# A change to a kernel

A Trainium2 kernel in raw Bass. Each change is traced through the code before it is run; then its result is given, and at the end why.

## The kernel

This version passes the check below. Parts that the changes do not touch are left out, as marked.

~~~python
import concourse.bass as bass
from concourse import mybir
from contextlib import ExitStack
def gnn_then_selected_lstm(
    nc: bass.Bass,
    x: bass.AP,
    src_main: bass.AP,
    src_tail: bass.AP,
    dst_main: bass.AP,
    dst_tail: bass.AP,
    ew_main: bass.AP,
    ew_tail: bass.AP,
    scalars: bass.AP,
    w_ih: bass.AP,
    w_hh: bass.AP,
    b_ih: bass.AP,
    b_hh: bass.AP,
    w_sel_state: bass.AP,
    w_sel_x: bass.AP,
    out: bass.AP,
):
    f32, f16, i32, u32 = mybir.dt.float32, mybir.dt.float16, mybir.dt.int32, mybir.dt.uint32
    ALU, ACT, AX = mybir.AluOpType, mybir.ActivationFunctionType, mybir.AxisListType
    P = 128
    N, D = x.shape
    RT = -(-N // P)
    NP = RT * P
    LAST = N - (RT - 1) * P
    KC = D // P
    S = w_sel_x.shape[2]
    G = 4
    SUB = D // P
    EC = src_main.shape[1]
    ET = src_tail.shape[0]
    ECP = -(-(EC + 1) // 2) * 2
    NN = NP * NP
    CW = NN // P + 1
    ITERS = 10
    COLS = [(c, min(512, NP - c)) for c in range(0, NP, 512)]
    TB = 250
    SG = S * G
    CHUNKS = (N // TB - 1) * SG
    TG = 25
    NBLK = N // TG
    EPS = 1e-5
    WARM = 5
    A, B = 11, 13
    GATE_SCALE = float(2 ** (A + B + 1))
    WB = 4
    WIT = S * KC * 2 // WB
    adj = [nc.dram_tensor(f"adjacency_{b}", (P * CW,), f32, kind="Internal").ap() for b in range(2)]
    gx_dram = nc.dram_tensor("gate_inputs", (SG, P, N, SUB), f32, kind="Internal").ap()
    lx_dram = nc.dram_tensor("logit_inputs", (NP, S), f32, kind="Internal").ap()
    pick_dram = nc.dram_tensor("guessed_sets", (NP,), i32, kind="Internal").ap()
    x1_dram = nc.dram_tensor("x1_rows", (NP, D), f32, kind="Internal").ap()
    ctx = ExitStack()
    with ctx:
        def sb(name, shape, dt, where=ctx):
            return where.enter_context(nc.sbuf_tensor(name, shape, dt))
        def sem(name):
            return ctx.enter_context(nc.semaphore(name))
        ident = sb("ident", [P, P], f32)
        ones = sb("ones", [P, P], f32)
        xT = sb("xT", [P, KC, NP], f32)
        scal = sb("scal", [1, 3 + S], f32)
        scal_b = sb("scal_b", [P, 3 + S], f32)
        ab = sb("ab", [P, 4], f32)
        stats = sb("stats", [P, RT, 6], f32)
        mv = sb("mv", [P, RT, 2], f32)
# ... lines 70 to 83 left out
        with ExitStack() as graph:
            X = sb("X", [P, RT, D], f32, graph)
            O0 = sb("O0", [P, RT, D], f32, graph)
            O1 = sb("O1", [P, RT, D], f32, graph)
            Adj = sb("Adj", [P, RT, NP], f32, graph)
            Adj1 = sb("Adj1", [P, CW], f32, graph)
            sim = sb("sim", [P, 2, NP], f32, graph)
            not_ident = sb("not_ident", [P, P], f32, graph)
            below = sb("below", [P, P], f32, graph)
            src_i = sb("src_i", [P, ECP], i32, graph)
            dst_i = sb("dst_i", [P, ECP], i32, graph)
            src_f = sb("src_f", [P, ECP], f32, graph)
            dst_f = sb("dst_f", [P, ECP], f32, graph)
            ew = sb("ew", [P, ECP], f32, graph)
            key = sb("key", [P, ECP], f32, graph)
            to_dump = sb("to_dump", [P, ECP], f32, graph)
            dump_i = sb("dump_i", [P, 1], i32, graph)
            dump_f = sb("dump_f", [P, 1], f32, graph)
            kdiag = sb("kdiag", [P, 2, P], f32, graph)
            same = sb("same", [P, 2, P], f32, graph)
            junk = sb("junk", [P, 2, P], f32, graph)
            earlier = sb("earlier", [P, 2], f32, graph)
            shift = sb("shift", [P, 2], f32, graph)
            total = sb("total", [P, 2, 1], f32, graph)
            where_ = sb("where_", [P, 2, 1], u32, graph)
            sumsq = sb("sumsq", [P, RT], f32, graph)
            den = sb("den", [P, RT], f32, graph)
            adn = sb("adn", [P, RT], f32, graph)
            bdn = sb("bdn", [P, RT], f32, graph)
        XB = Adj1[:, 0:RT * D].rearrange("p (t d) -> p t d", t=RT)
        WH = sb("WH", [P, S * KC, 2, 4, D], f16)
        with ExitStack() as project:
            wst = sb("wst", [P, WB, 2, D], f32, project)
            wih = sb("wih", [P, G, KC, D], f32, project)
            gstage = sb("gstage", [P, 2, TB, SUB], f32, project)
        gateT = sb("gateT", [P, G * SUB, 33], f32)
        gates = sb("gates", [P, G * SUB], f32)
        acts = sb("acts", [P, G * SUB + SUB], f32)
        cprod = sb("cprod", [P, 2 * SUB], f32)
        osig = sb("osig", [P, SUB], f32)
        tanc = sb("tanc", [P, SUB], f32)
        hfull = sb("hfull", [P, SUB], f32)
        hparts = sb("hparts", [P, SUB, 17], f16)
        lprod = sb("lprod", [P, S, 2 * SUB + 1], f32)
        lpart = sb("lpart", [P, S], f32)
        lmax = sb("lmax", [1, 1], f32)
        lmark = sb("lmark", [1, S], f32)
        pick = sb("pick", [1, 1], i32)
# ... lines 132 to 134 left out
        gx_next = sb("gx_next", [P, 2, TB, SUB], f32)
        lx_row = sb("lx_row", [1, NP, S], f32)
        pick_row = sb("pick_row", [1, NP], i32)
        x1_t = wih_next[:, 0:2, :, :].rearrange("p b k n -> p b (k n)")
        out_t = wih_next[:, 2:4, :, :].rearrange("p b k n -> p b (k n)")
        ps = ctx.enter_context(nc.psum_tensor("ps", [P, 8, 512], f32))
        gate_ps = ps[:, 0, :]
        logit_ps = ps[0:1, 1, 0:S]
        seal_ps = ps[0:1, 2, 0:1]
        unit_ps = ps[:, 3, 0:TB]
        x_in = sem("x_in")
        square_ready = sem("square_ready")
# ... lines 147 to 162 left out
        kd_ready = [sem(f"kd_ready{b}") for b in range(2)]
        kr_ready = [sem(f"kr_ready{b}") for b in range(2)]
        same_ready = [sem(f"same_ready{b}") for b in range(2)]
        earlier_ready = [sem(f"earlier_ready{b}") for b in range(2)]
        shift_ready = [sem(f"shift_ready{b}") for b in range(2)]
        total_mm = [sem(f"total_mm{b}") for b in range(2)]
        edge_out = [sem(f"edge_out{b}") for b in range(2)]
        places_ready = [sem(f"places_ready{b}") for b in range(2)]
        prop_ready = sem("prop_ready")
        scattered = [sem(f"scattered{b}") for b in range(2)]
        adj_in = sem("adj_in")
        adj_sum = sem("adj_sum")
        sim_mm = sem("sim_mm")
        sim_masked = sem("sim_masked")
        sim_exp = sem("sim_exp")
        adj_ready = sem("adj_ready")
        deg_mm = sem("deg_mm")
        prop_mm = sem("prop_mm")
        o_part = sem("o_part")
        o_ready = sem("o_ready")
        x1_ready = sem("x1_ready")
        x1_out = sem("x1_out")
        y_ready = sem("y_ready")
        lx_mm = sem("lx_mm")
        lx_ready = sem("lx_ready")
        lx_out = sem("lx_out")
        graph_free = sem("graph_free")
        wih_in = [sem(f"wih_in{g}") for g in range(G)]
        proj_mm = sem("proj_mm")
        proj_out = sem("proj_out")
        gx_stored = sem("gx_stored")
        whh_in = [sem(f"whh_in{b}") for b in range(WB)]
        whh_scaled = [sem(f"whh_scaled{b}") for b in range(WB)]
        whh_high = [sem(f"whh_high{b}") for b in range(WB)]
        whh_low = [sem(f"whh_low{b}") for b in range(WB)]
        wih_next_in = sem("wih_next_in")
        unit_mm = sem("unit_mm")
        unit_out = sem("unit_out")
# ... lines 201 to 230 left out
        EIT = ECP // 2
        NCH = len(COLS)
        TQ = [(q, min(4, RT - q)) for q in range(0, RT, 4)]
        NTQ = KC * len(TQ)
        block = ctx.enter_context(nc.Block())
        @block.sync
        def _(sp):
# ... lines 238 to 241 left out
            for b in range(2):
                sp.dma_start(adj[b].rearrange("(p n) -> p n", p=P), Adj1[:, :]).then_inc(adj_zeroed, 16)
            for b in range(2):
                sp.wait_ge(scattered[b], 16 * EIT)
            sp.dma_start(Adj[:, :, :], adj[0][0:NN].rearrange("(t p n) -> p t n", p=P, n=NP)).then_inc(adj_in, 16)
            sp.dma_start(Adj1[:, 0:RT * NP].rearrange("p (t n) -> p t n", t=RT),
                         adj[1][0:NN].rearrange("(t p n) -> p t n", p=P, n=NP)).then_inc(adj_in, 16)
            sp.wait_ge(x1_ready, 1)
            sp.dma_start(x1_dram.rearrange("(t p) d -> p t d", p=P), X[:, :, :]).then_inc(x1_out, 16)
# ... lines 251 to 257 left out
            def store(s, g):
                taken = sp.snap(s * (G * SUB) + (g * SUB + SUB + 8))
                landed = sp.snap(s * (16 * G) + (16 * g + 32))
                chunk = sp.snap(s * G + g)
                sp.wait_ge(proj_out, taken)
                sp.sem_inc(stage_seen, 1)
                sp.wait_ge(gx_stored, landed)
                sp.dma_start(gx_dram[bass.ds(chunk, 1), :, 0:TB, :].rearrange("a p t c -> p (a t c)"),
                             gstage[:, g % 2, :, :].rearrange("p t c -> p (t c)")).then_inc(gx_stored, 16)
# ... lines 267 to 284 left out
            def load_unit(c, u):
                sp.dma_start(wih_next[:, bass.ds(u, 1), :, :].rearrange("p a k n -> p (a k) n"),
                             w_units[:, bass.ds(c % SG, 1), :, bass.ds(u, 1), :].rearrange("p a k u n -> p (a k) (u n)")
                             ).then_inc(wih_next_in, 16)
            def store_chunk(c):
                sp.wait_ge(unit_out, sp.snap(c * SUB + (SUB + 1)))
                sp.wait_ge(gx_stored, sp.snap(c * 16 + 16 * (SG + 2)))
                sp.dma_start(gx_dram[bass.ds(c % SG, 1), :, bass.ds((c // SG) * TB + TB, TB), :].rearrange("a p t c -> p (a t c)"),
                             gx_next[:, bass.ds(c % 2, 1), :, :].rearrange("p a t c -> p (a t c)")).then_inc(gx_stored, 16)
# ... lines 294 to 315 left out
        def _(pool):
            pool.wait_ge(consts, 1)
            pool.affine_select(out=below[:, :], in_=ones[:, :], compare_op=ALU.is_gt, fill=0.0, base=0,
                               pattern=[[-1, P]], channel_multiplier=1).then_inc(masks, 1)
            pool.affine_select(out=not_ident[:, :], in_=ones[:, :], compare_op=ALU.not_equal, fill=0.0, base=0,
                               pattern=[[-1, P]], channel_multiplier=1).then_inc(masks, 1)
            pool.wait_ge(consts, 2)
            pool.affine_select(out=ident[:, :], in_=ident[:, :], compare_op=ALU.not_equal, fill=1.0, base=0,
                               pattern=[[-1, P]], channel_multiplier=1).then_inc(masks, 1)
            pool.iota(dump_i[:, :], pattern=[[0, 1]], base=NN, channel_multiplier=1).then_inc(masks, 1)
            last_word = pool.alloc_register("last_word")
            pool.reg_mov(last_word, P * CW - 1)
            pool.wait_ge(adj_zeroed, 32)
            for b in range(2):
                pool.sem_inc(places_free[b], 1)
            with pool.Fori(0, EIT) as i:
                n = pool.snap(i + 1)
                n16 = pool.snap(i * 16 + 16)
                for b in range(2):
                    pool.wait_ge(places_ready[b], n)
                    pool.wait_ge(edge_out[b], n)
                    pool.sem_inc(scatter_seen, 1)
                    pool.indirect_dma_start(
                        out=adj[b].rearrange("(n a) -> n a", a=1),
                        out_offset=bass.IndirectOffsetOnAxis(ap=where_[:, b, :], axis=0),
                        in_=total[:, b, :], in_offset=None, compute_op=ALU.add,
                        bounds_check=last_word, oob_is_err=True).then_inc(scattered[b], 16)
                for b in range(2):
                    pool.wait_ge(scattered[b], n16)
                    pool.sem_inc(places_free[b], 1)
            for b in range(WB):
                pool.sem_inc(whh_low[b], 1)
            with pool.Fori(0, WIT) as i:
                n = pool.snap(i + 1)
                for b in range(WB):
                    j = 2 * (b % 2)
                    chunk = bass.ds(i * (WB // 2) + b // 2, 1)
                    pool.wait_ge(whh_high[b], n)
                    pool.tensor_tensor(WH[:, chunk, 1, j:j + 2, :].rearrange("p a j n -> p (a j n)"),
                                       wst[:, b, :, :].rearrange("p j n -> p (j n)"),
                                       WH[:, chunk, 0, j:j + 2, :].rearrange("p a j n -> p (a j n)"),
                                       ALU.subtract).then_inc(whh_low[b], 1)
            pool.wait_ge(rows_in, 32)
            pool.wait_ge(lx_ready, 2)
            pool.tensor_copy(lprod[0:1, :, 2 * SUB], lx_row[0:1, 0, :]).then_inc(lx0_set, 1)
            def side_steps(t, n, n2):
                pool.wait_ge(lpart_ready, n)
                pool.tensor_copy(lprod[0:1, :, 2 * SUB:2 * SUB + 1].rearrange("a s c -> a (s c)"),
                                 lx_row[0:1, bass.ds(t + 1, 1), :].rearrange("a t s -> a (t s)")).then_inc(lx_next, 1)
                pool.wait_ge(h_full, n2)
                pool.tensor_copy(hist[:, :, bass.ds(t, 1)].rearrange("p s t -> p (s t)"), hfull[:, :]).then_inc(hist_free, 1)
            with pool.Fori(0, N) as t:
                side_steps(t, pool.snap(t + 1), pool.snap(t * 2 + 2))
        @block.scalar
        def _(act):
            chain = [0]
            def link(ins):
                chain[0] += 1
                ins.then_inc(a, 1)
                act.wait_ge(a, chain[0])
# ... lines 376 to 384 left out
            act.wait_ge(scal_mm, 2)
            act.activation(ab[:, 0:2], scal_b[:, 0:2], ACT.Exp).then_inc(ab_ready, 1)
            act.activation(ab[:, 2:3], scal_b[:, 2:3], ACT.Exp, scale=-2.0).then_inc(ab_ready, 1)
            def take_root(n):
                act.wait_ge(square_ready, n)
                act.activation(root[:, :], square[:, :], ACT.Sqrt).then_inc(root_ready, 1)
            take_root(1)
            take_root(2)
            def evacuate_transposes(first):
                for k in range(KC):
                    for q, (r0, m) in enumerate(TQ):
                        i = first + k * len(TQ) + q
                        act.wait_ge(trans_mm, i + 1)
                        act.activation(xT[:, k, r0 * P:(r0 + m) * P], ps[:, i % 8, 0:m * P], ACT.Copy).then_inc(trans_out, 1)
            evacuate_transposes(0)
            act.wait_ge(ab_ready, 3)
            for r in range(RT):
                for c, (c0, m) in enumerate(COLS):
                    act.wait_ge(sim_mm, NCH * r + c + 1)
                    if c0 <= r * P < c0 + m:
                        act.wait_ge(sim_masked, r + 1)
                    if r >= 2:
                        act.wait_ge(adj_ready, r - 1)
                    act.activation(sim[:, r % 2, c0:c0 + m], ps[:, 2 + 3 * (r % 2) + c, 0:m], ACT.Exp,
                                   scale=ab[:, 3:4]).then_inc(sim_exp, 1)
            take_root(3)
            evacuate_transposes(NTQ)
            act.wait_ge(x1_out, 16)
            act.wait_ge(graph_free, 1)
            w_v = w_hh.rearrange("p (c b n) -> p c b n", c=S * KC, b=2)
            def load_half(i, b):
                act.wait_ge(whh_low[b], act.snap(i + 1))
                act.dma_start(wst[:, b, :, :].rearrange("p j n -> p (j n)"),
                              w_v[:, bass.ds(i * (WB // 2) + b // 2, 1), b % 2, :].rearrange("p a n -> p (a n)")).then_inc(whh_in[b], 16)
            def split_halves(i, more):
                for b in range(WB):
                    j = 2 * (b % 2)
                    if b + 2 < WB:
                        load_half(i, b + 2)
                    elif more:
                        load_half(act.snap(i + 1), b + 2 - WB)
                    act.wait_ge(whh_in[b], act.snap(i * 16 + 16))
                    act.activation(wst[:, b, :, 0:3 * P], wst[:, b, :, 0:3 * P], ACT.Copy, scale=float(2 ** (A - 1))).then_inc(whh_scaled[b], 1)
                    act.activation(wst[:, b, :, 3 * P:D], wst[:, b, :, 3 * P:D], ACT.Copy, scale=float(2 ** A)).then_inc(whh_scaled[b], 1)
                    act.wait_ge(whh_scaled[b], act.snap(i * 2 + 2))
                    act.activation(WH[:, bass.ds(i * (WB // 2) + b // 2, 1), 0, j:j + 2, :].rearrange("p a j n -> p (a j n)"),
                                   wst[:, b, :, :].rearrange("p j n -> p (j n)"), ACT.Copy).then_inc(whh_high[b], 1)
            for b in range(2):
                load_half(act.snap(0), b)
            with act.Fori(0, WIT - 1) as i:
                split_halves(i, True)
            split_halves(act.snap(WIT - 1), False)
            act.activation(root[:, :], square[:, :], ACT.Tanh)
            def act_block(i, b, stored):
                act.wait_ge(gblk_in[b], act.snap(i * 16 + 16))
                with act.Fori(0, TG) as tl:
                    n = act.snap(i * (2 * TG) + tl + (b * TG + 1))
                    act.wait_ge(pick_ready, n)
                    act.sem_inc(pick_seen, 1)
                    r = act.value_load(pick[0:1, 0:1], min_val=1, max_val=S)
                    act.activation(gateT[:, :, 32:33].rearrange("p (g c) a -> p g (c a)", g=G),
                                   gblk[:, b, bass.ds(r * G - G, G), bass.ds(tl, 1), :].rearrange("p s t c -> p s (t c)"),
                                   ACT.Copy).then_inc(gx_set, 1)
                    act.wait_ge(gates_ready, n)
                    act.activation(acts[:, 0:G * SUB], gates[:, :], ACT.Tanh, scale=1.0 / GATE_SCALE).then_inc(acts_ready, 1)
# ... lines 450 to 473 left out
        def _(dve):
            chain = [0]
            def link(ins):
                chain[0] += 1
                ins.then_inc(v, 1)
                dve.wait_ge(v, chain[0])
            dve.memset(X[:, RT - 1, :], 0.0).then_inc(zero_set, 1)
            dve.memset(Adj1[:, :], 0.0).then_inc(zero_set, 1)
            dve.memset(ones[:, :], 1.0).then_inc(consts, 1)
            dve.memset(ident[:, :], 0.0).then_inc(consts, 1)
            dve.memset(src_i[:, :], 0)
            dve.memset(dst_i[:, :], 0)
# ... lines 486 to 488 left out
            dve.wait_ge(scal_mm, 1)
            dve.tensor_copy(scal_b[:, :], ps[:, 7, 0:3 + S]).then_inc(scal_mm, 1)
            dve.wait_ge(ab_ready, 2)
            dve.tensor_scalar(ab[:, 3:4], ab[:, 2:3], 0.25, None, ALU.mult).then_inc(ab_ready, 1)
            roots = [0]
            def inverse_root(to):
                roots[0] += 1
                dve.sem_inc(square_ready, 1)
                dve.wait_ge(root_ready, roots[0])
                link(dve.reciprocal(to[:, :], root[:, :]))
                link(dve.tensor_tensor(newton[:, :], to[:, :], to[:, :], ALU.mult))
                link(dve.tensor_tensor(newton[:, :], newton[:, :], square[:, :], ALU.mult))
                link(dve.tensor_scalar(newton[:, :], newton[:, :], -0.5, 1.5, ALU.mult, ALU.add))
                link(dve.tensor_tensor(to[:, :], to[:, :], newton[:, :], ALU.mult))
            def layernorm_stats():
                for r in range(RT):
                    dve.bn_stats(stats[:, r, :], X[:, r, :]).then_inc(v, 1)
                    chain[0] += 1
                dve.wait_ge(v, chain[0])
                for r in range(RT):
                    dve.bn_aggr(mv[:, r, :], stats[:, r, :]).then_inc(v, 1)
                    chain[0] += 1
                dve.wait_ge(v, chain[0])
                link(dve.tensor_scalar(square[:, :], mv[:, :, 1], EPS, None, ALU.add))
                inverse_root(rstd)
# ... lines 514 to 521 left out
            for r in range(RT):
                dve.tensor_scalar(O1[:, r, :], O0[:, r, :], sumsq[:, r:r + 1], None, ALU.mult).then_inc(xn_ready, 1)
            dve.wait_ge(masks, 4)
            link(dve.tensor_copy(dump_f[:, :], dump_i[:, :]))
# ... lines 526 to 535 left out
            with dve.Fori(0, EIT) as i:
# ... lines 537 to 539 left out
                for b in range(2):
                    dve.tensor_scalar(kdiag[:, b, :], ident[:, :], kcol[b], None, ALU.mult).then_inc(kd_ready[b], 1)
                for b in range(2):
                    dve.wait_ge(kr_ready[b], n)
                    dve.tensor_scalar(same[:, b, :], ps[:, 2 * b, 0:P], kcol[b], None, ALU.is_equal).then_inc(same_ready[b], 1)
                    dve.scalar_tensor_tensor(out=junk[:, b, :], in0=ps[:, 2 * b, 0:P], scalar=kcol[b], in1=below[:, :],
                                             op0=ALU.is_equal, op1=ALU.mult, accum_out=earlier[:, b:b + 1]).then_inc(earlier_ready[b], 1)
                for b in range(2):
                    dve.wait_ge(earlier_ready[b], n)
                    dve.scalar_tensor_tensor(out=shift[:, b:b + 1], in0=earlier[:, b:b + 1], scalar=1.0, in1=dcol[b],
                                             op0=ALU.min, op1=ALU.mult).then_inc(shift_ready[b], 1)
                for b in range(2):
                    dve.wait_ge(shift_ready[b], n)
                    dve.wait_ge(places_free[b], n)
                    dve.tensor_tensor(where_[:, b, :], shift[:, b:b + 1], kcol[b], ALU.add).then_inc(places_ready[b], 1)
                    dve.wait_ge(total_mm[b], n)
                    dve.tensor_copy(total[:, b, :], ps[:, 2 * b + 1, 0:1]).then_inc(edge_out[b], 1)
            dve.wait_ge(adj_in, 32)
            for r in range(RT):
                dve.tensor_tensor(Adj[:, r, :], Adj[:, r, :], Adj1[:, r * NP:(r + 1) * NP], ALU.add).then_inc(adj_sum, 1)
            for r in range(RT):
                c = r // 4
                q = r * P - COLS[c][0]
                dve.wait_ge(sim_mm, NCH * r + c + 1)
                blk = ps[:, 2 + 3 * (r % 2) + c, q:q + P]
                dve.tensor_tensor(blk, blk, not_ident[:, :], ALU.mult).then_inc(sim_masked, 1)
                dve.wait_ge(adj_sum, r + 1)
                dve.wait_ge(sim_exp, NCH * (r + 1))
                dve.tensor_tensor(Adj[:, r, :], Adj[:, r, :], sim[:, r % 2, :], ALU.mult).then_inc(adj_ready, 1)
            dve.wait_ge(deg_mm, 1)
            link(dve.tensor_scalar(den[:, :], ps[:, 0, 0:RT], ab[:, 0:1], ab[:, 1:2], ALU.mult, ALU.add))
            link(dve.tensor_scalar(den[:, :], den[:, :], ab[:, 0:1], None, ALU.add))
            link(dve.reciprocal(den[:, :], den[:, :]))
            link(dve.tensor_scalar(adn[:, :], den[:, :], ab[:, 0:1], None, ALU.mult))
            link(dve.tensor_scalar(bdn[:, :], den[:, :], ab[:, 1:2], None, ALU.mult))
            for r in range(RT):
                link(dve.tensor_scalar(XB[:, r, :], O0[:, r, :], bdn[:, r:r + 1], None, ALU.mult))
            dve.sem_inc(prop_ready, 1)
            with dve.Fori(0, ITERS // 2) as i:
                for half, (old, new) in enumerate(((O0, O1), (O1, O0))):
                    for r in range(RT):
                        dve.scalar_tensor_tensor(out=new[:, r, :], in0=old[:, r, :], scalar=adn[:, r:r + 1], in1=XB[:, r, :],
                                                 op0=ALU.mult, op1=ALU.add).then_inc(o_part, 1)
                    for r in range(RT):
                        n = dve.snap(i * (2 * RT) + (half * RT + r + 1))
                        dve.wait_ge(o_part, n)
                        dve.wait_ge(prop_mm, n)
                        dve.scalar_tensor_tensor(out=new[:, r, :], in0=ps[:, r % 8, :], scalar=adn[:, r:r + 1], in1=new[:, r, :],
                                                 op0=ALU.mult, op1=ALU.add).then_inc(o_ready, 1)
                    dve.wait_ge(o_ready, n)
            dve.wait_ge(o_ready, ITERS * RT)
            for r in range(RT):
                link(dve.tensor_tensor(X[:, r, :], X[:, r, :], O0[:, r, :], ALU.add))
            dve.sem_inc(x1_ready, 1)
            layernorm_stats()
            for r in range(RT):
                dve.tensor_scalar(O1[:, r, :], X[:, r, :], mv[:, r, 0:1], rstd[:, r:r + 1], ALU.subtract, ALU.mult).then_inc(y_ready, 1)
            dve.wait_ge(small_in, 16 * 5)
            dve.wait_ge(lx_mm, 1)
            bsel = scal_b[:, 3:3 + S].rearrange("p (a s) -> p a s", a=1).broadcast_to([P, RT, S])
            link(dve.tensor_tensor(lx_t[:, :, :], ps[:, 0, 0:RT * S].rearrange("p (t s) -> p t s", s=S), bsel, ALU.add))
            link(dve.memset(lx_t[0:1, 0, :], 0.0))
            link(dve.memset(lx_t[0:1, 0, 0:1], 1.0))
            link(dve.tensor_reduce(lx_m[:, :], lx_t[:, :, :], AX.X, ALU.max))
            link(dve.tensor_tensor(lx_w[:, :, :], lx_t[:, :, :], lx_m[:, :].rearrange("p (t a) -> p t a", a=1).broadcast_to([P, RT, S]), ALU.is_ge))
            link(dve.tensor_tensor(lx_w[:, :, :], lx_w[:, :, :], ramp[:, :].rearrange("p (a s) -> p a s", a=1).broadcast_to([P, RT, S]), ALU.mult))
            dve.tensor_reduce(pick_t[:, :], lx_w[:, :, :], AX.X, ALU.max).then_inc(lx_ready, 1)
            link(dve.tensor_tensor(biases[:, :], biases[:, :], bias2[:, :], ALU.add))
            bv = biases[:, :].rearrange("p (s g c) -> p s g c", s=S, g=G)
            link(dve.tensor_scalar(bv[:, :, 0:3, :], bv[:, :, 0:3, :], GATE_SCALE / 2, None, ALU.mult))
            link(dve.tensor_scalar(bv[:, :, 3:4, :], bv[:, :, 3:4, :], GATE_SCALE, None, ALU.mult))
            link(dve.tensor_scalar(wsel[:, :, 0:SUB], wsel[:, :, 0:SUB], 0.5, None, ALU.mult))
            link(dve.tensor_scalar(wsel[:, :, SUB:2 * SUB], wsel[:, :, SUB:2 * SUB], float(2.0 ** -(B + 1)), None, ALU.mult))
            gv = gscale[:, :].rearrange("p (s g c) -> p s g c", s=S, g=G)
            link(dve.memset(gv[:, :, 0:3, :], GATE_SCALE / 2))
# ... lines 615 to 618 left out
            dve.sem_inc(gx_stored, 32)
            with dve.Fori(0, S) as s:
                for c in range(G * SUB):
                    if c % SUB == 0:
                        dve.wait_ge(gx_stored, dve.snap(s * (16 * G) + 16 * (c // SUB + 1)))
                    dve.wait_ge(proj_mm, dve.snap(s * (G * SUB) + (c + 1)))
                    dve.tensor_scalar(gstage[:, c // SUB % 2, :, c % SUB], ps[:, c % 8, 0:TB], GATE_SCALE if c // SUB == 3 else GATE_SCALE / 2,
                                      biases[:, bass.ds(s * (G * SUB) + c, 1)], ALU.mult, ALU.add).then_inc(proj_out, 1)
            for b in range(WB):
                dve.wait_ge(whh_low[b], WIT + 1)
# ... lines 629 to 638 left out
            dve.wait_ge(lx0_set, 1)
            dve.tensor_reduce(lpart[:, :], lprod[:, :, :], AX.X, ALU.add).then_inc(lpart_ready, 1)
            def choose(n):
                dve.wait_ge(logits_mm, n)
                dve.tensor_reduce(lmax[:, :], logit_ps, AX.X, ALU.max).then_inc(lmax_ready, 1)
                dve.wait_ge(lmax_ready, n)
                dve.scalar_tensor_tensor(out=lmark[:, :], in0=logit_ps, scalar=lmax[:, 0:1], in1=ramp[0:1, :],
                                         op0=ALU.is_ge, op1=ALU.mult).then_inc(lmark_ready, 1)
                dve.wait_ge(lmark_ready, n)
                dve.tensor_reduce(pick[:, :], lmark[:, :], AX.X, ALU.max).then_inc(pick_ready, 1)
            def cell(n, n2):
# ... lines 650 to 652 left out
                dve.wait_ge(gx_set, n)
                dve.tensor_reduce(gates[:, :], gateT[:, :, 0:33:16], AX.X, ALU.add).then_inc(gates_ready, 1)
                dve.wait_ge(acts_ready, n)
                dve.scalar_tensor_tensor(out=cprod[:, :], in0=acts[:, 0:2 * SUB], scalar=1.0, in1=acts[:, 3 * SUB:5 * SUB],
                                         op0=ALU.add, op1=ALU.mult).then_inc(cprod_ready, 1)
                dve.tensor_scalar(osig[:, :], acts[:, 2 * SUB:3 * SUB], 1.0, float(2 ** B), ALU.add, ALU.mult).then_inc(osig_ready, 1)
                dve.wait_ge(cprod_ready, n)
                dve.scalar_tensor_tensor(out=acts[:, 4 * SUB:5 * SUB], in0=cprod[:, SUB:2 * SUB], scalar=0.5, in1=cprod[:, 0:SUB],
                                         op0=ALU.mult, op1=ALU.add).then_inc(c_ready, 1)
                dve.wait_ge(osig_ready, n)
                dve.wait_ge(lx_next, n)
# ... lines 664 to 670 left out
                dve.wait_ge(h_full, n2)
                dve.tensor_tensor(hparts[:, :, 16], hfull[:, :], hparts[:, :, 0], ALU.subtract).then_inc(h_ready, 1)
            def logit_parts(n):
                dve.wait_ge(lprod_c, n)
                dve.tensor_tensor(lprod[:, :, SUB:2 * SUB], hfull[:, :].rearrange("p (a c) -> p a c", a=1).broadcast_to([P, S, SUB]),
                                  wsel[:, :, SUB:2 * SUB], ALU.mult).then_inc(lprod_h, 1)
                dve.wait_ge(lprod_h, n)
                dve.tensor_reduce(lpart[:, :], lprod[:, :, :], AX.X, ALU.add).then_inc(lpart_ready, 1)
            choose(1)
            dve.sem_inc(unit_out, 1)
            def step(t):
                n = dve.snap(t + 1)
                cell(n, dve.snap(t * 2 + 2))
                logit_parts(n)
                choose(dve.snap(t + 2))
                return n
            with dve.Fori(0, CHUNKS) as c:
                with dve.Fori(0, SUB) as u:
# ... lines 689 to 692 left out
                    dve.tensor_scalar(gx_next[:, bass.ds(c % 2, 1), :, bass.ds(u, 1)].rearrange("p a t c -> p (a t c)"), unit_ps,
                                      gscale[:, bass.ds(column, 1)], biases[:, bass.ds(column, 1)],
                                      ALU.mult, ALU.add).then_inc(unit_out, 1)
            with dve.Fori(CHUNKS * SUB, N - 1) as t:
                step(t)
            cell(N, 2 * N)
            for t in range(RT):
# ... lines 700 to 707 left out
                for s in range(SUB):
                    dve.scalar_tensor_tensor(out=out_v[:, s, :, :],
                                             in0=ps[0:rows, 2 + b, s * P:(s + 1) * P].rearrange("p (j q) -> p j q", j=4),
                                             scalar=float(2.0 ** -(B + 1)), in1=x1_v[:, s, :, :],
                                             op0=ALU.mult, op1=ALU.add).then_inc(out_sum, 1)
        @block.tensor
        def _(pe):
            pe.wait_ge(consts, 1)
            pe.wait_ge(small_in, 16 * 5)
            nc.tensor.matmul(ps[:, 7, 0:3 + S], ones[0:1, :], scal[0:1, :], start=True, stop=True).then_inc(scal_mm, 1)
            pe.wait_ge(masks, 4)
            pe.wait_ge(scal_mm, 2)
            def transposes(src, first, ready, want):
                for k in range(KC):
                    for q, (r0, m) in enumerate(TQ):
                        i = first + k * len(TQ) + q
                        if i >= 8:
                            pe.wait_ge(trans_out, i - 7)
                        for r in range(r0, r0 + m):
                            if k == 0:
                                pe.wait_ge(ready, r + 1)
                            last = nc.tensor.transpose(ps[:, i % 8, (r - r0) * P:(r - r0 + 1) * P],
                                                       src[:, r, k * P:(k + 1) * P], ident[:, :])
                        last.then_inc(trans_mm, 1)
            transposes(O1, 0, xn_ready, 0)
            pe.wait_ge(trans_out, NTQ)
            with pe.Fori(0, EIT) as i:
                n = pe.snap(i + 1)
                for b in range(2):
                    pe.wait_ge(kd_ready[b], n)
                    nc.tensor.matmul(ps[:, 2 * b, 0:P], ones[:, :], kdiag[:, b, :], start=True, stop=True).then_inc(kr_ready[b], 1)
                for b in range(2):
                    pe.wait_ge(same_ready[b], n)
                    nc.tensor.matmul(ps[:, 2 * b + 1, 0:1], same[:, b, :], ew[:, bass.ds(i * 2 + b, 1)],
                                     start=True, stop=True).then_inc(total_mm[b], 1)
            pe.wait_ge(edge_out[0], EIT)
            pe.wait_ge(edge_out[1], EIT)
            for r in range(RT):
                for c, (c0, m) in enumerate(COLS):
                    if r >= 2:
                        pe.wait_ge(sim_exp, NCH * (r - 2) + c + 1)
                    for k in range(KC):
                        last = nc.tensor.matmul(ps[:, 2 + 3 * (r % 2) + c, 0:m], xT[:, k, r * P:(r + 1) * P],
                                                xT[:, k, c0:c0 + m], start=(k == 0), stop=(k == KC - 1))
                    last.then_inc(sim_mm, 1)
            pe.wait_ge(adj_ready, RT)
            for r in range(RT):
                for c in range(RT):
                    last = nc.tensor.matmul(ps[:, 0, r:r + 1], Adj[:, c, r * P:(r + 1) * P], ones[:, 0:1],
                                            start=(c == 0), stop=(c == RT - 1))
            last.then_inc(deg_mm, 1)
            pe.wait_ge(prop_ready, 1)
            with pe.Fori(0, ITERS // 2) as i:
                for half, old in enumerate((O0, O1)):
                    if half == 1:
                        pe.wait_ge(o_ready, pe.snap(i * (2 * RT) + RT))
                    for r in range(RT):
                        if r >= 8:
                            pe.wait_ge(o_ready, pe.snap(i * (2 * RT) + (half * RT + r - 7)))
                        for c in range(RT):
                            last = nc.tensor.matmul(ps[:, r % 8, :], Adj[:, c, r * P:(r + 1) * P], old[:, c, :],
                                                    start=(c == 0), stop=(c == RT - 1))
                        last.then_inc(prop_mm, 1)
                pe.wait_ge(o_ready, pe.snap(i * (2 * RT) + 2 * RT))
            transposes(O1, NTQ, y_ready, 0)
            pe.wait_ge(trans_out, 2 * NTQ)
            pe.sem_inc(graph_free, 1)
            for t in range(RT):
                for k in range(KC):
                    last = nc.tensor.matmul(ps[:, 0, t * S:(t + 1) * S], xT[:, k, t * P:(t + 1) * P], wselx[:, k, :],
                                            start=(k == 0), stop=(k == KC - 1))
            last.then_inc(lx_mm, 1)
            pe.wait_ge(lx_ready, 1)
            with pe.Fori(0, S) as s:
                n16 = pe.snap(s * 16 + 16)
                for g in range(G):
                    pe.wait_ge(wih_in[g], n16)
                    for u in range(SUB):
                        c = g * SUB + u
                        pe.wait_ge(proj_out, pe.snap(s * (G * SUB) + (c + 1)))
                        for k in range(KC):
                            last = nc.tensor.matmul(ps[:, c % 8, 0:TB], wih[:, g, k, u * P:(u + 1) * P],
                                                    xT[:, k, 0:TB], start=(k == 0), stop=(k == KC - 1))
                        last.then_inc(proj_mm, 1)
            for b in range(WB):
                pe.wait_ge(whh_low[b], WIT + 1)
            def products(s, n, first):
                if first:
                    pe.wait_ge(h_ready, n)
                for k in range(KC):
                    for part in range(2):
                        if first and k == 1 and part == 0:
                            pe.wait_ge(lpart_ready, n)
                            nc.tensor.matmul(logit_ps, ones[:, 0:1], lpart[:, :], start=True, stop=True).then_inc(logits_mm, 1)
                        for j in range(4):
                            nc.tensor.matmul(gate_ps[32 * j:32 * j + 17, :], hparts[:, k, :], WH[:, s * KC + k, part, j, :],
                                             start=(k == 0 and part == 0), stop=(k == KC - 1 and part == 1),
                                             tile_position=(0, 32 * j))
            def products_of(chosen, n, first):
                with pe.If_lt(chosen, 3):
                    with pe.If_lt(chosen, 2):
                        products(3, n, first)
                    with pe.Else():
                        products(2, n, first)
                with pe.Else():
                    with pe.If_lt(chosen, 4):
                        products(1, n, first)
                    with pe.Else():
                        products(0, n, first)
# ... lines 817 to 821 left out
            def step(t, n):
                pe.reg_load(guess, pick_row[0:1, bass.ds(t, 1)])
                products_of(guess, n, True)
                pe.wait_ge(pick_ready, n)
                pe.sem_inc(pick_seen, 1)
                pe.reg_load(chosen, pick[0:1, 0:1])
                with pe.If_ne(chosen, guess):
                    products_of(chosen, n, False)
                nc.tensor.matmul(seal_ps, hparts[:, 0, 0:1], hparts[:, 0, 0:1], start=True, stop=True).then_inc(gates_mm, 1)
            def unit(c, u, n, w_in):
                pe.wait_ge(wih_next_in, w_in)
                pe.wait_ge(unit_out, n)
                for k in range(KC):
                    last = nc.tensor.matmul(unit_ps, wih_next[:, u, k, :], xT[:, k, bass.ds((c // SG) * TB + TB, TB)],
                                            start=(k == 0), stop=(k == KC - 1))
                last.then_inc(unit_mm, 1)
            with pe.Fori(0, CHUNKS) as c:
                with pe.Fori(0, SUB) as u:
# ... lines 840 to 859 left out
            for t in range(RT):
# ... lines 861 to 863 left out
                for s in range(SUB):
                    last = nc.tensor.transpose(ps[0:rows, 2 + t % 2, s * P:(s + 1) * P], hist[:, s, t * P:t * P + rows], ident[:, :])
                last.then_inc(out_mm, 1)
def kernel(**inputs):
    import numpy as np
# ... lines 869 to 872 left out
    P, D, S = 128, get["x"].shape[1], get["L0_ffn_W_ih"].shape[0]
# ... lines 874 to 876 left out
    def cut(a):
        return a[:main].reshape(P, main // P), a[main:].reshape(edges - main, 1)
    def by_unit(a):
        a = a.reshape(S, 4, 4, 4, 32)[::-1, order]
        return a.transpose(2, 4, 0, 1, 3).reshape(P, S * 16)
# ... lines 882 to 904 left out
    for name, a in arrays.items():
        a = np.ascontiguousarray(a)
        given[f"in_{name}"] = a
        args.append(nc.dram_tensor(f"in_{name}", a.shape, mb.dt.from_np(a.dtype), kind="ExternalInput").ap())
    out = nc.dram_tensor("out_rows", get["x"].shape, mb.dt.from_np(get["x"].dtype), kind="ExternalOutput").ap()
# ... lines 910 to 913 left out
~~~

## The check

Each version is built for the chip and then run in the instruction-level simulator with its race detector on. The run must end, and the outputs must be finite and agree with the reference within bounds. A version can fail by a data race, a semaphore race, a deadlock, NaN or inf, wrong values, a read of memory that it has not written, or a refusal by the build. The simulator fills memory that was never written with NaN and refuses most reads of bytes that still belong to an earlier tile.

## Change 1, to the kernel above

~~~diff
--- before.py
+++ after.py
@@ -45,6 +45,7 @@
     EPS = 1e-5
     WARM = 5
     A, B = 11, 13
+    MS, OS = 15, 11
     GATE_SCALE = float(2 ** (A + B + 1))
     WB = 4
     WIT = S * KC * 2 // WB
@@ -110,7 +111,12 @@
             den = sb("den", [P, RT], f32, graph)
             adn = sb("adn", [P, RT], f32, graph)
             bdn = sb("bdn", [P, RT], f32, graph)
-        XB = Adj1[:, 0:RT * D].rearrange("p (t d) -> p t d", t=RT)
+        M_parts = Adj1[:, 0:RT * NP].bitcast(f16).rearrange("p (a t n) -> p a t n", a=2, t=RT)
+        O_parts = [o[:, :, :].bitcast(f16).rearrange("p t (a d) -> p a t d", a=2) for o in (O0, O1)]
+        adj_words = Adj[:, :, :].rearrange("p t n -> p (t n)")
+        XB = adj_words[:, 0:RT * D].rearrange("p (t d) -> p t d", t=RT)
+        T = adj_words[:, RT * D:2 * RT * D].rearrange("p (t d) -> p t d", t=RT)
+        inv_b = sim[:, 0, :]
         WH = sb("WH", [P, S * KC, 2, 4, D], f16)
         with ExitStack() as project:
             wst = sb("wst", [P, WB, 2, D], f32, project)
@@ -178,8 +184,12 @@
         adj_ready = sem("adj_ready")
         deg_mm = sem("deg_mm")
         prop_mm = sem("prop_mm")
-        o_part = sem("o_part")
-        o_ready = sem("o_ready")
+        m_ready = sem("m_ready")
+        m_high = sem("m_high")
+        m_low = sem("m_low")
+        t_ready = sem("t_ready")
+        t_high = sem("t_high")
+        t_low = sem("t_low")
         x1_ready = sem("x1_ready")
         x1_out = sem("x1_out")
         y_ready = sem("y_ready")
@@ -343,6 +353,18 @@
                 for b in range(2):
                     pool.wait_ge(scattered[b], n16)
                     pool.sem_inc(places_free[b], 1)
+            for r in range(RT):
+                pool.wait_ge(m_high, r + 1)
+                pool.tensor_tensor(M_parts[:, 1, r, :], Adj[:, r, :], M_parts[:, 0, r, :], ALU.subtract).then_inc(m_low, 1)
+            def low_part(new, r, n):
+                pool.wait_ge(t_high, n)
+                pool.tensor_tensor(new[:, 1, r, :], T[:, r, :], new[:, 0, r, :], ALU.subtract).then_inc(t_low, 1)
+            for r in range(RT):
+                low_part(O_parts[1], r, r + 1)
+            with pool.Fori(0, ITERS // 2) as i:
+                for half in range(2):
+                    for r in range(RT):
+                        low_part(O_parts[half], r, pool.snap(i * (2 * RT) + (RT + half * RT + r + 1)))
             for b in range(WB):
                 pool.sem_inc(whh_low[b], 1)
             with pool.Fori(0, WIT) as i:
@@ -407,6 +429,18 @@
                         act.wait_ge(adj_ready, r - 1)
                     act.activation(sim[:, r % 2, c0:c0 + m], ps[:, 2 + 3 * (r % 2) + c, 0:m], ACT.Exp,
                                    scale=ab[:, 3:4]).then_inc(sim_exp, 1)
+            for r in range(RT):
+                act.wait_ge(m_ready, r + 1)
+                act.activation(M_parts[:, 0, r, :], Adj[:, r, :], ACT.Copy).then_inc(m_high, 1)
+            def high_part(new, r, n):
+                act.wait_ge(t_ready, n)
+                act.activation(new[:, 0, r, :], T[:, r, :], ACT.Copy).then_inc(t_high, 1)
+            for r in range(RT):
+                high_part(O_parts[1], r, r + 1)
+            with act.Fori(0, ITERS // 2) as i:
+                for half in range(2):
+                    for r in range(RT):
+                        high_part(O_parts[half], r, act.snap(i * (2 * RT) + (RT + half * RT + r + 1)))
             take_root(3)
             evacuate_transposes(NTQ)
             act.wait_ge(x1_out, 16)
@@ -567,31 +601,40 @@
                 dve.wait_ge(sim_exp, NCH * (r + 1))
                 dve.tensor_tensor(Adj[:, r, :], Adj[:, r, :], sim[:, r % 2, :], ALU.mult).then_inc(adj_ready, 1)
             dve.wait_ge(deg_mm, 1)
-            link(dve.tensor_scalar(den[:, :], ps[:, 0, 0:RT], ab[:, 0:1], ab[:, 1:2], ALU.mult, ALU.add))
-            link(dve.tensor_scalar(den[:, :], den[:, :], ab[:, 0:1], None, ALU.add))
-            link(dve.reciprocal(den[:, :], den[:, :]))
-            link(dve.tensor_scalar(adn[:, :], den[:, :], ab[:, 0:1], None, ALU.mult))
-            link(dve.tensor_scalar(bdn[:, :], den[:, :], ab[:, 1:2], None, ALU.mult))
+            for c, (c0, m) in enumerate(COLS):
+                link(dve.tensor_scalar(inv_b[:, c0:c0 + m], ps[:, c, 0:m], ab[:, 0:1], ab[:, 1:2], ALU.mult, ALU.add))
+            link(dve.tensor_scalar(inv_b, inv_b, ab[:, 0:1], None, ALU.add))
+            link(dve.reciprocal(inv_b, inv_b))
+            for r in range(RT):
+                link(dve.scalar_tensor_tensor(out=junk[:, 0, :], in0=inv_b[:, r * P:(r + 1) * P], scalar=1.0, in1=ident[:, :],
+                                              op0=ALU.mult, op1=ALU.mult, accum_out=den[:, r:r + 1]))
+            link(dve.tensor_scalar(adn[:, :], den[:, :], ab[:, 0:1], float(2 ** MS), ALU.mult, ALU.mult))
+            link(dve.tensor_scalar(bdn[:, :], den[:, :], ab[:, 1:2], float(2 ** OS), ALU.mult, ALU.mult))
+            link(dve.tensor_scalar(inv_b, inv_b, ab[:, 0:1], float(2 ** MS), ALU.mult, ALU.mult))
+            for r in range(RT):
+                link(dve.tensor_tensor(Adj[:, r, :], Adj[:, r, :], inv_b, ALU.mult))
+                blk = Adj[:, r, r * P:(r + 1) * P]
+                dve.scalar_tensor_tensor(out=blk, in0=ident[:, :], scalar=adn[:, r:r + 1], in1=blk,
+                                         op0=ALU.mult, op1=ALU.add).then_inc(m_ready, 1)
+            dve.wait_ge(m_low, RT)
+            for r in range(RT):
+                dve.tensor_scalar(T[:, r, :], O0[:, r, :], float(2 ** OS), None, ALU.mult).then_inc(t_ready, 1)
             for r in range(RT):
                 link(dve.tensor_scalar(XB[:, r, :], O0[:, r, :], bdn[:, r:r + 1], None, ALU.mult))
             dve.sem_inc(prop_ready, 1)
             with dve.Fori(0, ITERS // 2) as i:
-                for half, (old, new) in enumerate(((O0, O1), (O1, O0))):
+                for half in range(2):
                     for r in range(RT):
-                        dve.scalar_tensor_tensor(out=new[:, r, :], in0=old[:, r, :], scalar=adn[:, r:r + 1], in1=XB[:, r, :],
-                                                 op0=ALU.mult, op1=ALU.add).then_inc(o_part, 1)
-                    for r in range(RT):
-                        n = dve.snap(i * (2 * RT) + (half * RT + r + 1))
-                        dve.wait_ge(o_part, n)
-                        dve.wait_ge(prop_mm, n)
-                        dve.scalar_tensor_tensor(out=new[:, r, :], in0=ps[:, r % 8, :], scalar=adn[:, r:r + 1], in1=new[:, r, :],
-                                                 op0=ALU.mult, op1=ALU.add).then_inc(o_ready, 1)
-                    dve.wait_ge(o_ready, n)
-            dve.wait_ge(o_ready, ITERS * RT)
-            for r in range(RT):
-                link(dve.tensor_tensor(X[:, r, :], X[:, r, :], O0[:, r, :], ALU.add))
+                        dve.wait_ge(prop_mm, dve.snap(i * (2 * RT) + (half * RT + r + 1)))
+                        dve.scalar_tensor_tensor(out=T[:, r, :], in0=ps[:, r % 8, :], scalar=float(2.0 ** -MS), in1=XB[:, r, :],
+                                                 op0=ALU.mult, op1=ALU.add).then_inc(t_ready, 1)
+            dve.wait_ge(t_ready, (ITERS + 1) * RT)
+            for r in range(RT):
+                link(dve.scalar_tensor_tensor(out=X[:, r, :], in0=T[:, r, :], scalar=float(2.0 ** -OS), in1=X[:, r, :],
+                                              op0=ALU.mult, op1=ALU.add))
             dve.sem_inc(x1_ready, 1)
             layernorm_stats()
+            dve.wait_ge(t_low, (ITERS + 1) * RT)
             for r in range(RT):
                 dve.tensor_scalar(O1[:, r, :], X[:, r, :], mv[:, r, 0:1], rstd[:, r:r + 1], ALU.subtract, ALU.mult).then_inc(y_ready, 1)
             dve.wait_ge(small_in, 16 * 5)
@@ -751,24 +794,23 @@
                                                 xT[:, k, c0:c0 + m], start=(k == 0), stop=(k == KC - 1))
                     last.then_inc(sim_mm, 1)
             pe.wait_ge(adj_ready, RT)
-            for r in range(RT):
-                for c in range(RT):
-                    last = nc.tensor.matmul(ps[:, 0, r:r + 1], Adj[:, c, r * P:(r + 1) * P], ones[:, 0:1],
-                                            start=(c == 0), stop=(c == RT - 1))
+            for c, (c0, m) in enumerate(COLS):
+                for r in range(RT):
+                    last = nc.tensor.matmul(ps[:, c, 0:m], ones[:, :], Adj[:, r, c0:c0 + m], start=(r == 0), stop=(r == RT - 1))
             last.then_inc(deg_mm, 1)
             pe.wait_ge(prop_ready, 1)
             with pe.Fori(0, ITERS // 2) as i:
-                for half, old in enumerate((O0, O1)):
-                    if half == 1:
-                        pe.wait_ge(o_ready, pe.snap(i * (2 * RT) + RT))
+                for half in range(2):
+                    old = O_parts[1 - half]
                     for r in range(RT):
-                        if r >= 8:
-                            pe.wait_ge(o_ready, pe.snap(i * (2 * RT) + (half * RT + r - 7)))
+                        pe.wait_ge(t_ready, pe.snap(i * (2 * RT) + (half * RT + r + RT - (1 if r < RT - 8 else 7))))
                         for c in range(RT):
-                            last = nc.tensor.matmul(ps[:, r % 8, :], Adj[:, c, r * P:(r + 1) * P], old[:, c, :],
-                                                    start=(c == 0), stop=(c == RT - 1))
+                            if r == 0:
+                                pe.wait_ge(t_low, pe.snap(i * (2 * RT) + (half * RT + c + 1)))
+                            for m_part, o_part in ((0, 0), (0, 1), (1, 0)):
+                                last = nc.tensor.matmul(ps[:, r % 8, :], M_parts[:, m_part, c, r * P:(r + 1) * P], old[:, o_part, c, :],
+                                                        start=(c == 0 and m_part + o_part == 0), stop=(c == RT - 1 and m_part == 1))
                         last.then_inc(prop_mm, 1)
-                pe.wait_ge(o_ready, pe.snap(i * (2 * RT) + 2 * RT))
             transposes(O1, NTQ, y_ready, 0)
             pe.wait_ge(trans_out, 2 * NTQ)
             pe.sem_inc(graph_free, 1)
~~~

### Trace

1. Hunks in order.
- Constants `MS, OS = 15, 11`.
- Views: `M_parts` (f16, two halves over `Adj1`), `O_parts` (f16 pairs over `O1`/`O0`), `XB` and `T` over `Adj`, `inv_b` over `sim[:, 0, :]`.
- Semaphores `o_part`, `o_ready` go; `m_ready`, `m_high`, `m_low`, `t_ready`, `t_high`, `t_low` come.
- Pool: writes low parts of M and O, before `whh_low` is seeded.
- Act: writes high parts, before `take_root(3)`.
- DVE: row-wise degree, inverse, scaled M, `T`, new update, new X sum, a wait on `t_low`.
- PE: degree by `ones` into banks 0 to NCH-1; propagation by three f16 products into bank `r % 8`.

2. Sizes. `reshape(S, 4, 4, 4, 32)` gives D = 512, KC = SUB = 4. N is not printed. It is a multiple of 250, and the banks `2 + 3 * (r % 2) + c` permit at most three column chunks. N = 1250 gives RT = 10, NP = 1280, NCH = 3; this serves as the worked case. `Adj1` has CW = 12801 words; `M_parts` takes 12800 words = 25600 f16 = 2·10·1280. `XB` and `T` need 2·10·512 = 10240 of the 12800 words of `Adj`. No tensor is added, so no space grows. Net four semaphores are added; the printed list is far below 256.

3. Is the degree the same quantity? Before, column r of bank 0 held the sum over c and k of `Adj[k, c, r*P+p]`. Now `ones^T @ Adj[:, r, c0:c0+m]`, summed over r, puts the same column sum on every partition. Chunks 512, 512, 256 go to banks 0, 1, 2. Bank 2 was last read by act's Exp and edited by the DVE mask. `pe.wait_ge(adj_ready, RT)` follows DVE's `wait_ge(sim_exp, NCH*(r+1))`, so both are finished. `deg_mm` sits on the last matmul, and matmuls complete in order.

4. `inv_b` overlays `sim[:, 0, :]`. Could a reader of `sim` remain? Its last readers are the DVE multiplies carrying `adj_ready`; PE waits for all, then DVE waits on `deg_mm`. Act writes no more `sim`. Each DVE step on `inv_b`, `junk`, `den`, `adn`, `bdn` is linked, so no same-engine read depends on the pipeline drain.

5. Algebra. inv = 1/(a·deg + b + a), as before. Masking with `ident` and accumulating gives `den[p, r]`, the inverse of row r·128+p. `Adj * inv_b` scales column n by a·inv·2^15; the diagonal block gains `ident * adn`. Then `T = ps * 2^-15 + XB`, with XB scaled by 2^11, yields 2^11·O. The final sum multiplies by 2^-11. This agrees with the removed form.

6. Does f16 overflow? With nonnegative edge weights a column of M plus b·inv sums to one, so M·2^15 stays at or below 32768. If O0 is the layernorm of x (its writing lines, 514 to 521, are left out), its elements are bounded by sqrt(511) ≈ 22.6, and 22.6·2048 ≈ 46300, below 65504. Convex mixing does not enlarge it. The omitted low·low product is about 2^-22 relative. The edge weights are not printed, so the sign remains an assumption.

7. M split. DVE links the multiply on `Adj[:, r, :]`, then the block update increments `m_ready`. Act waits r+1 and writes the high part into `Adj1`; pool waits `m_high` r+1, then writes the low part. `Adj1` was last read by `adj_sum`, which precedes `adj_ready`. `dve.wait_ge(m_low, RT)` precedes the first write of `T` and `XB` over `Adj`; m_low = 10 implies m_high = 10, so both readers are done. `prop_ready` comes later, covering PE's reads of M.

8. Initial O. `T[:, r] = O0·2^11` raises `t_ready` to 10; act and pool fill `O_parts[1]`, i.e. O1. Old readers of O1, the first transposes, were consumed by `trans_mm` in act. XB reads O0 and is linked before `prop_ready`. O0 is first overwritten at t_ready = 11, after prop_mm 1, which needs prop_ready.

9. First half, i = 0, half 0, base 0. `old = O_parts[1]`. At r = 0 PE waits t_ready 9, then t_low 1..10 as c advances. Pool and act write `O_parts[0]` at n = 11..20. Half 1 reads `O_parts[0]` with t_low 11..20, writes `O_parts[1]` at 21..30. Middle trip i = 2, half 0: base 40, t_low 41..50, which are exactly the low parts of i = 1, half 1 (n = 20+10+10+1.. = 41..50). Last, i = 4 half 1: base 90, t_low 91..100; output n = 101..110 = 11·RT. Pool, act and DVE totals agree.

10. Can `T[:, r]` be overwritten before its readers finish? DVE waits for prop_mm base+r+1. The group at r = 0 of that half waited for t_low through base+10, so pool read all ten tiles, and each pool read followed act's `t_high`. Parts of `new` are likewise safe: the first write needs a prop_mm of this half, after every PE read of the previous half.

11. PSUM banks. r = 8 needs the reader of r = 0: t_ready ≥ base+11; the formula gives base+8+10-7 = base+11. r = 0 reuses the bank of the former r = 8: needs base+9, and gets 0+10-1 = 9. r = 1 needs and gets base+10. r = 2 needs base+3, gets base+5; r = 7 gets base+10, available from the previous half. Nothing waits for a future result. At RT = 12, r = 3 waits base+14 against base+15 obtainable, also live. At half 0 of i = 0 the DVE degree readers of banks 0 to 2 were linked before `prop_ready`.

12. Accumulation: `start` only at c = 0 with parts (0, 0); `stop` at c = RT-1, part (1, 0), the last product. One group per bank, both operands f16, 512 columns in one bank.

13. Tail. The removed final `o_ready` wait on PE: does anything protect O1 and the banks? `transposes` waits on `y_ready`, incremented after DVE's `t_ready` 110 and `t_low` 110 waits. That same wait keeps O1's f32 write behind pool's and act's last f16 writes. `graph_free` follows, so reuse by `wst` and `WH` comes after T's readers. Act reaches `take_root(3)` after high parts that need only t_ready; pool needs only t_high; no cycle appears. SP's loads into the reused region sit in left-out lines and are not judged.

14. Operand rules. Pool touches only SBUF; mixed f32/f16 subtraction into f16 matches the instruction type of the WH split. DVE takes one PSUM input in the new update. A pointer scalar beside an immediate is legal. The f16 view has partition step 2·12801 elements; starts are aligned. PE now holds about forty snapped expressions in one loop body; the Trainium skill does not say how many registers that takes.

15. Weighing. No certain fault was found. The riskiest access is the rewriting of `T` and of `new` while act, pool and PE still work; `pe.wait_ge(t_low, ...)` followed by DVE's `prop_mm` wait closes it. Residual risk lies in register use, the view over the sliced `Adj1`, and unseen weights. The forecast is a pass.

Verdict before the run: it passes the check (chance of passing: 84 in 100).

### Result

The version passed the check.

## Why change 1 passed

A near version failed with a data race:

~~~text
PsumBankConflict: PSUM bank conflict (core 0): PE WRITE(ps) and the earlier DVE READ(ps) both use PSUM bank 0, partitions 0-31, and nothing orders them: the earlier instruction is DVE instruction #1188 and engine PE is only synchronized with DVE instructions through #1182.
[cut]
~~~

From that version to this one:

~~~diff
--- before.py
+++ after.py
@@ -804,5 +804,5 @@
                     old = O_parts[1 - half]
                     for r in range(RT):
-                        pe.wait_ge(t_ready, pe.snap(i * (2 * RT) + (half * RT + r + RT - 7)))
+                        pe.wait_ge(t_ready, pe.snap(i * (2 * RT) + (half * RT + r + RT - (1 if r < RT - 8 else 7))))
                         for c in range(RT):
                             if r == 0:
~~~

The tightest place is the reuse of `ps[:, r % 8, :]` from one half to the next. Write base for `i * (2 * RT) + half * RT`, and take RT = 10 (N is not printed). The previous half's tiles 8 and 9 use banks 0 and 1, and their DVE reads raise `t_ready` to base+9 and base+10. The passing wait ends in `RT - (1 if r < RT - 8 else 7)`, so r = 0 waits for base+9 and r = 1 for base+10. From r = 2 to r = 7 the wait is base+r+3, and the reader of the same bank raised base+r+1. At r = 8 the wait is base+11, the current half's r = 0 reader.

The near version used `RT - 7` for every r, so r = 0 waited only for base+3. The next wait, `t_low` base+1, adds nothing before the first matmul into bank 0. The message names bank 0, DVE #1188 and synchronization only through #1182. That gap of six equals base+9 minus base+3, so the pair is likely tile 8's read and the next half's r = 0 write. At r = 1 its own wait was also short (base+4 against base+10), but the group at r = 0 had by then waited for `t_low` through base+10, which follows `t_ready` base+10 by way of pool and act. So r = 1 was already ordered, and only r = 0 was open.

The rule is in the message. The PSUM page likewise makes two engines on one bank and quadrant at once a `PSUM_COLLISION`, with no arbitration.

On a chip. No chip run of this version is shown, and a pass in the simulator leaves that open.

The trace in hindsight. The forecast was right. Step 11 decided it: it recounts to base+9 needed and obtained at r = 0, which is where the near version breaks, base+10 at r = 1, and base+11 at r = 8. Steps 9 and 10 recount correctly as well, 41..50 in the middle trip and 101..110 in the last. Step 2 guessed N = 1250; the gap of six in the near message fits RT = 10, where RT = 12 would give four. Step 6 rested on left-out lines for O0 and on assumed nonnegative edge weights; the pass settles that values stayed finite and accurate for these inputs only. It also settles step 14's doubts on register use and the sliced f16 view for the build, and step 13's unseen loads for the simulator.

To carry over. When a per-tile wait replaces an end-of-half wait and the tile count exceeds the eight PSUM banks in rotation, compute for each tile index which earlier tile last used its bank, across the half boundary as well as within it. Compare that reader's semaphore count with the value waited for, before the first matmul into the bank.
